# A change to a kernel

A Trainium2 kernel in Tile. Each change is traced through the code before it is run; then its result is given, and at the end why.

## The inputs

From the reference program:

~~~python
kernel_name = 'mk_adaln_d1_jaxref_r4_9c84b6'
~~~

The reference program's inputs, by name, type and shape:

~~~text
L0_attn_X: float32 [4, 512, 512]
L0_attn_W_in: float32 [1536, 512]
L0_attn_b_in: float32 [1536]
L0_attn_W_out: float32 [512, 512]
L0_attn_b_out: float32 [512]
L0_ffn_gate_w: float32 [64, 512]
L0_ffn_gu_w: float32 [64, 256, 512]
L0_ffn_dp_w: float32 [64, 512, 128]
L0_ffn_sh_gate_w: float32 [128, 512]
L0_ffn_sh_up_w: float32 [128, 512]
L0_ffn_sh_down_w: float32 [512, 128]
L0_ffn_sh_gate1_w: float32 [1, 512]
L0_c: float32 [4, 512]
L0_wmod: float32 [512, 3072]
~~~

## The kernel

This version passes the check below. Parts that the changes do not touch are left out, as marked.

~~~python
from contextlib import ExitStack
import concourse.bass as bass
from concourse import mybir
from concourse.masks import make_identity
from concourse._compat import with_exitstack
F32 = mybir.dt.float32
FR = mybir.dt.float32r
F16 = mybir.dt.float16
BF = mybir.dt.bfloat16
I32 = mybir.dt.int32
U32 = mybir.dt.uint32
AF = mybir.ActivationFunctionType
ALU = mybir.AluOpType
AX = mybir.AxisListType
PSUM = bass.MemoryType.PSUM
DRAM = bass.MemoryType.DRAM
P = 128
D = 512
KC = 4
NT = 2048
NB = 4
NE = 64
ROW = 528
CAPS = [384] * 4 + [336] * 4 + [304] * 8 + [288] * 8 + [272] * 8 + [256] * 32
@with_exitstack
def adaln_block_kernel(ctx, tc, A, out, caps=CAPS, dbg=None):
    nc = tc.nc
    V, S, G, T = nc.vector, nc.scalar, nc.gpsimd, nc.tensor
    dma = nc.sync.dma_start
    dram = ctx.enter_context(tc.tile_pool(name="dram", bufs=1, space=DRAM))
    keep = ctx.enter_context(tc.tile_pool(name="keep", bufs=1))
    rows_d = [dram.tile([NB, D], F32, name=f"rows{j}") for j in range(6)]
    base_d = dram.tile([NT, D], F32, name="base_d")
    x1_d = dram.tile([NT, D], F32, name="x1_d")
    xs_d = dram.tile([NT, D], F32, name="xs_d")
    table = dram.tile([NT + P, ROW], F32, name="table")
    acc = [dram.tile([NT + P, D], F32, name=f"acc{j}") for j in range(2)]
    ident = keep.tile([P, P], F32, name="ident")
    make_identity(nc, ident)
    ones = keep.tile([P, 1], F32, name="ones")
    V.memset(ones, 1.0)
# ... lines 42 to 63 stand in the diff
    pad_row = keep.tile([P, 1], F32, name="pad_row")
    V.tensor_scalar(pad_row, iota_p, float(NT + 1), None, ALU.add)
    er_f = keep.tile([P, NE], F32, name="er_f")
    er_i = keep.tile([1, NE], I32, name="er_i")
    caps_f = keep.tile([P, NE], F32, name="caps_f")
    dma(caps_f, A["caps"].broadcast_to([P, NE]))
    olist = keep.tile([P, 2, NE], F32, name="olist")
    nov = keep.tile([1, 1], I32, name="nov")
    turn_f = keep.tile([P, 1], F32, name="turn_f")
    V.memset(turn_f, 0.0)
    idx = keep.tile([P, 3, NE], I32, name="idx")
# ... lines 75 to 81 stand in the diff
    def mm3(ps, pairs):
        n = len(pairs)
        for i, (lh, ll, rh, rl) in enumerate(pairs):
# ... lines 85 to 99 stand in the diff
        def staged(nm, src):
            t = big.tile([P, KC, D], F32, name=nm, tag="big")
# ... lines 102 to 115 stand in the diff
            return staged(f"wm{j}", A["wmod"][:, j * D:(j + 1) * D])
        def mod_part(j, wm):
            ps = pm.tile([P, D], F32, name=f"psm{j}", tag="pm")[:NB]
            for k in range(KC):
# ... lines 120 to 128 stand in the diff
            V.scalar_tensor_tensor(ab, sg, -1.0, ab, ALU.add, ALU.mult)
            return ab
        ms = [mod_load(0), mod_load(1)]
        x_pre = {}
        def load_x(t):
            x = wk.tile([P, D], F32, name=f"x{t}", tag="x", bufs=4)
            dma(x, A["X"][t * P:(t + 1) * P])
            x_pre[t] = x
        for t in range(4):
            load_x(t)
        ps = mod_part(0, ms[0])
        V.tensor_copy(sa_r, ps)
        ps = mod_part(1, ms[1])
        V.tensor_scalar(ca_r, ps, 1.0, None, ALU.add)
        pc = pm.tile([P, 2, KC, NB], F32, name="pc", tag="pm")
        for i, r in enumerate((sa_r, ca_r)):
# ... lines 145 to 160 stand in the diff
            V.tensor_tensor(ca_r, ga, ca_r, ALU.mult)
            dma(rows_d[0], ca_r)
            V.tensor_tensor(sa_r, sa_r, bo4, ALU.add)
# ... lines 164 to 173 stand in the diff
        OH = W.tile([P, KC, D], FR, name="OH")
        OL = W.tile([P, KC, D], FR, name="OL")
        gH = W.tile([P, KC, 65], FR, name="gH")
        gL = W.tile([P, KC, 65], FR, name="gL")
        def w_out():
# ... lines 179 to 188 stand in the diff
            G.tensor_tensor(a, tv, cst[:, 0:1].broadcast_to([P, 2, P]), ALU.mult)
            s = wk.tile([P, 2, P], F32, name="rs" + nm, tag="rs")
            G.tensor_tensor(s[:, 0], tv[:, 1], cst[:, 1], ALU.mult)
            G.tensor_tensor(s[:, 1], tv[:, 0], cst[:, 2], ALU.mult)
            G.tensor_tensor(tv, a, s, ALU.add)
        hs, rg, kvs, qs, ac, h2s, th, rl, pos, sel = {}, {}, {}, {}, {}, {}, {}, {}, {}, {}
        def h_prep(b, u):
            mv = sm.tile([P, 2, 2], F32, name=f"mv{b}{u}", tag="mv")
            xs = []
            for i in range(2):
                t = b * 4 + u * 2 + i
                if t not in x_pre:
                    load_x(t)
                x = x_pre[t]
                bs = sm.tile([P, 6], F32, name=f"bs{t}", tag="bs")
                V.bn_stats(bs, x)
                V.bn_aggr(mv[:, i], bs)
                xs.append(x)
            ve = sm.tile([P, 2], F32, name=f"ve{b}{u}", tag="ve")
            V.tensor_scalar(ve, mv[:, :, 1], 1e-5, None, ALU.add)
            rs = sm.tile([P, 2], F32, name=f"rstd{b}{u}", tag="rstd")
            G.tensor_tensor(rs, ve, mhalf[:, :2], ALU.pow)
            hH, hL = hs[b, u] = pair(f"h{b}{u}")
            ns = []
            for i in range(2):
                t = b * 4 + u * 2 + i
                n = wk.tile([P, D], F32, name=f"n{t}", tag="n")
                V.tensor_scalar(n, xs[i], mv[:, i, 0:1], rs[:, i:i + 1], ALU.subtract, ALU.mult)
                ns.append(n)
            for kk in range(2):
                ps = pt.tile([P, 2, 256], F32, name=f"psh{b}{u}{kk}", tag="pt")
                hf = wk.tile([P, 2, 256], F32, name=f"hf{b}{u}{kk}", tag="hf")
                for q in range(2):
                    k = kk * 2 + q
                    for i in range(2):
                        T.transpose(ps[:, q, i * P:(i + 1) * P], ns[i][:, k * P:(k + 1) * P], ident)
                    S.activation(hf[:, q], ps[:, q], AF.Identity, scale=col[:, 1, k, b:b + 1], bias=col[:, 0, k, b:b + 1])
                split(hH[:, kk * 2:kk * 2 + 2], hL[:, kk * 2:kk * 2 + 2], hf, S, V)
            if (b, u) != (0, 0):
                residual(b, u, xs, ns)
            return b, u, xs, ns
        def residual(b, u, xs, ns):
            if b not in rg:
                rg[b] = row(0, b), row(1, b)
            rg1, rg0 = rg[b]
            for i in range(2):
# ... lines 235 to 243 stand in the diff
            hH, hL = hs[b, i // 2]
            tsl = slice(i % 2 * P, i % 2 * P + P)
            jsl = slice(j * D, (j + 1) * D)
            mm3(ps, [(hH[:, k, tsl], hL[:, k, tsl], WH[:, k, jsl], WL[:, k, jsl]) for k in range(KC)])
            return ps
        def qkv(b, i):
            cst = wk.tile([P, 3, P], F32, name=f"cst{b}{i}", tag="cst")
            dma(cst, A["rot"][i * P:(i + 1) * P])
            kt = wk.tile([P, D], F32, name=f"kt{b}{i}", tag="kt")
            V.tensor_tensor(kt, proj(b, i, 1), b_in[:, D:2 * D], ALU.add)
            rope(kt, cst, f"k{b}{i}")
            vt = wk.tile([P, D], F32, name=f"vt{b}{i}", tag="vt")
            V.tensor_tensor(vt, proj(b, i, 2), b_in[:, 2 * D:], ALU.add)
            sq = wk.tile([P, D], BF, name=f"sq{b}{i}", tag="sq", bufs=1)
            ss = sm.tile([P, 1], F32, name=f"ss{b}{i}", tag="ss")
            S.activation(sq, kt, AF.Square, accum_out=ss)
            sc = sm.tile([P, 1], F32, name=f"sc{b}{i}", tag="sc")
            V.tensor_scalar(sc, ss, 1e-24, None, ALU.max)
            rn = sm.tile([P, 1], F32, name=f"rn{b}{i}", tag="rn")
            G.tensor_tensor(rn, sc, mhalf[:, :1], ALU.pow)
            if i == 0:
                kvs[b] = wk.tile([P, D], F32, name=f"kvs{b}", tag="kvs", bufs=1)
# ... lines 266 to 272 stand in the diff
                psa = pm.tile([P, KC], F32, name=f"psa{b}", tag="pm")
                for k in range(KC):
                    T.matmul(psa[:, k:k + 1], kvs[b][:, k * P:(k + 1) * P], ones, start=True, stop=True)
                ac[b] = sm.tile([P, KC], F32, name=f"ac{b}", tag="ac")
                V.tensor_copy(ac[b], psa)
        def out_proj(b, u):
            t0 = b * 4 + u * 2
            nm = f"{b}{u}"
            yH, yL = pair(f"y{nm}")
            for kk in range(2):
                ps = pt.tile([P, 2, 256], F32, name=f"psy{nm}{kk}", tag="pt")
                for q in range(2):
                    k = kk * 2 + q
                    for i in range(2):
                        T.transpose(ps[:, q, i * P:(i + 1) * P], qs[b, u * 2 + i][:, k * P:(k + 1) * P], ident)
                    S.activation(yH[:, k], ps[:, q], AF.Copy, scale=ac[b][:, k:k + 1])
                    V.scalar_tensor_tensor(yL[:, k], ps[:, q], ac[b][:, k:k + 1], yH[:, k].bitcast(F32), ALU.mult, ALU.subtract)
            if u == 0:
                rl[b] = row(2, b), row(3, b), row(4, b)
            rga, rcb, rsb = rl[b]
            for i in range(2):
                t = t0 + i
# ... lines 295 to 303 stand in the diff
                dma(x1_d[t * P:(t + 1) * P], x1)
                bs = sm.tile([P, 6], F32, name=f"bt{t}", tag="bs")
                V.bn_stats(bs, x1)
                m2 = sm.tile([P, 2], F32, name=f"m2{t}", tag="m2")
                V.bn_aggr(m2, bs)
                v2 = sm.tile([P, 1], F32, name=f"v2{t}", tag="v2")
                V.tensor_scalar(v2, m2[:, 1:2], 1e-5, None, ALU.add)
                r2 = sm.tile([P, 1], F32, name=f"r2{t}", tag="r2")
                G.tensor_tensor(r2, v2, mhalf[:, :1], ALU.pow)
                mr = sm.tile([P, 1], F32, name=f"mr{t}", tag="mr")
                V.scalar_tensor_tensor(mr, m2[:, 0:1], -1.0, r2, ALU.mult, ALU.mult)
                S.activation(x1, x1, AF.Identity, scale=r2, bias=mr)
                G.tensor_tensor(x1, x1, rcb, ALU.mult)
                G.tensor_tensor(x1, x1, rsb, ALU.add)
        def route(b, u):
            t0 = b * 4 + u * 2
            nm = f"{b}{u}"
            tH, tL = pair(f"t{nm}")
            for kk in range(2):
                ps = pt.tile([P, 2, 256], F32, name=f"pst{nm}{kk}", tag="pt")
                for q in range(2):
                    k = kk * 2 + q
                    for i in range(2):
                        T.transpose(ps[:, q, i * P:(i + 1) * P], h2s[t0 + i][:, k * P:(k + 1) * P], ident)
# ... lines 328 to 334 stand in the diff
                T.transpose(pl[:, i], lt[:, i * P:(i + 1) * P], ident[:65, :65])
            lg = sm.tile([P, 2, 65], F32, name=f"lg{nm}", tag="lg", bufs=2)
            S.copy(lg, pl)
# ... lines 338 to 344 stand in the diff
                mp = sm.tile([P, NE], F32, name=f"mp{nm}{i}", tag="mp", bufs=2)
                V.match_replace(mp, m8[:, i], lg[:, i, :NE], -3.0e38)
                V.tensor_tensor(sl[:, i], mp, lg[:, i, :NE], ALU.not_equal)
            V.tensor_copy(eid_all[:, bsl], i8)
            ex = sm.tile([P, 2, 8], F32, name=f"ex{nm}", tag="ex")
            V.tensor_tensor(ex, m8, m8[:, :, 0:1].broadcast_to([P, 2, 8]), ALU.subtract)
            S.activation(ex, ex, AF.Exp)
            es = sm.tile([P, 2], F32, name=f"es{nm}", tag="es")
            V.tensor_reduce(es, ex, AX.X, ALU.add)
            V.reciprocal(es, es)
            V.tensor_tensor(w_all[:, bsl], ex, es[:, :, None].broadcast_to([P, 2, 8]), ALU.mult)
            for t in (t0, t0 + 1):
                S.copy(h2s[t][:, D:D + 8], eid_all[:, t])
                S.copy(h2s[t][:, D + 8:D + 16], w_all[:, t])
                dma(table[t * P:(t + 1) * P], h2s[t])
            sg = sm.tile([P, 2], F32, name=f"sgt{nm}", tag="sgt")
            S.activation(sg, lg[:, :, 64], AF.Exp, scale=-1.0)
            V.tensor_scalar(sg, sg, 1.0, None, ALU.add)
            V.reciprocal(sg_all[:, bsl], sg)
            ps_ = pos[b, u] = sm.tile([P, 2, NE], F32, name=f"pos{nm}", tag="pos", bufs=4)
            for i in range(2):
                pp = pm.tile([P, 2, NE], F32, name=f"pp{nm}{i}", tag="pm")
                T.matmul(pp[:, 0], upper, sl[:, i], start=True, stop=True)
                T.matmul(pp[:, 1], onesh, sl[:, i], start=True, stop=True)
                V.tensor_tensor(ps_[:, i], pp[:, 0], cnt, ALU.add)
                V.tensor_tensor(cnt, pp[:, 1], cnt, ALU.add)
# ... lines 371 to 401 stand in the diff
        late = h_prep(0, 0)
        w_in(0)
        scratch_rows()
        residual(*late)
        qkv(0, 0)
        qkv(0, 1)
        h_prep(0, 1)
        w_out()
        qkv(0, 2)
        late_rows()
# ... lines 412 to 418 stand in the diff
            dma(a.rearrange("(a p) d -> p a d", p=P), zt[:, None, :D].broadcast_to([P, 17, D]))
        for b in range(NB):
            n = b + 1
            more = n < NB
            if more:
                qkv(n, 0)
            out_proj(b, 0)
            if more:
                qkv(n, 1)
                if n + 1 < NB:
                    h_prep(n + 1, 0)
            if b:
                place(b - 1, 1)
            route(b, 0)
            out_proj(b, 1)
            if more:
                qkv(n, 2)
            route(b, 1)
            if more:
                qkv(n, 3)
                if n + 1 < NB:
# ... lines 440 to 466 stand in the diff
        pso = pm.tile([P, 2], F32, name="pso", tag="pm")
# ... lines 468 to 489 stand in the diff
        V.tensor_copy(tT, pst)
# ... lines 491 to 506 stand in the diff
        V.memset(zf, 0.0)
        for j in range(2):
            V.tensor_copy(inH[j], zf)
            V.tensor_copy(inL[j], zf)
        c2.enter_context(tc.manual_schedule(engines={mybir.EngineType.SP, mybir.EngineType.PE}))
        def weights(src, nm):
            raw = wp.tile([P, 1536], F32, name=f"raw{nm}", tag="raw")
            dma(raw, src)
            wH = wp.tile([P, 1536], FR, name=f"wH{nm}", tag="wH", bufs=3)
            wL = wp.tile([P, 1536], FR, name=f"wL{nm}", tag="wL", bufs=3)
            split(wH, wL, raw, S, V)
            return wH, wL
        class Unit:
            def __init__(self, nm, cap, par):
                self.nm, self.cap, self.par = nm, cap, par
                self.rows = [min(P, cap - j * P) for j in range((cap + P - 1) // P)]
            def load(self):
                self.g = [ep.tile([P, ROW], F32, name=f"g{self.nm}{j}", tag="g", bufs=8) for j in range(len(self.rows))]
                self.fetch()
            def turn(self):
                nm, g = self.nm, self.g
                self.hH = ep.tile([P, KC, 384], FR, name=f"ehH{nm}", tag="hH", bufs=3)
                self.hL = ep.tile([P, KC, 384], FR, name=f"ehL{nm}", tag="hL", bufs=3)
                for j, R in enumerate(self.rows):
                    ps = pt.tile([P, KC, P], F32, name=f"pe{nm}{j}", tag="pt")
                    for k in range(KC):
                        T.transpose(ps[:, k, :R], g[j][:R, k * P:(k + 1) * P], ident[:R, :R])
                    split(self.hH[:, :, j * P:j * P + R], self.hL[:, :, j * P:j * P + R], ps[:, :, :R], S, V)
# ... lines 535 to 543 stand in the diff
                sil = ep.tile([P, 384], F32, name=f"esil{nm}", tag="sil")
                S.activation(sil[:, :cap], pgs[0][:, :cap], AF.Silu)
                V.tensor_tensor(sil[:, :cap], sil[:, :cap], pgs[1][:, :cap], ALU.mult)
                split(inH[self.par][:, :cap], inL[self.par][:, :cap], sil[:, :cap], S, V)
            def down(self):
# ... lines 549 to 555 stand in the diff
                    self.store(j, o)
        class Shared(Unit):
            def __init__(self, u):
                super().__init__(f"s{u}", 256, u % 2)
                self.u = u
            def fetch(self):
                for j in range(2):
                    t = self.u * 2 + j
                    dma(self.g[j][:, :D], table[t * P:(t + 1) * P, :D])
                if self.u == 0:
                    Shared.w = weights(A["ws"], "s")
                if self.u % 2 == 0:
                    Shared.gb = ep.tile([P, D], F32, name=f"gb{self.u}", tag="gb")
                    dma(Shared.gb, rows_d[5][self.u // 2:self.u // 2 + 1].broadcast_to([P, D]))
                self.row = Shared.gb
            def weigh(self):
                pass
            def ws(self, j):
                return sg_all[:, self.u * 2 + j:self.u * 2 + j + 1]
            def store(self, j, o):
                t = self.u * 2 + j
                x1 = ep.tile([P, D], F32, name=f"sx{t}", tag="sx")
                dma(x1, x1_d[t * P:(t + 1) * P])
                G.tensor_tensor(o, o, self.row, ALU.mult)
                G.tensor_tensor(x1, x1, o, ALU.add)
                dma(xs_d[t * P:(t + 1) * P], x1)
        class Routed(Unit):
            tick = 0
# ... lines 584 to 588 left out
            def fetch(self):
                e = nc.sync.value_load(er_i[:1, self.r:self.r + 1], min_val=0, max_val=NE - 1)
                self.w = weights(A["wp"][bass.ds(e, 1)].rearrange("o p n -> (o p) n"), self.nm)
                for j, R in enumerate(self.rows):
                    G.indirect_dma_start(out=self.g[j][:R], out_offset=None, in_=table, in_offset=self.rows_of(j),
                                         bounds_check=NT + P - 1, oob_is_err=True)
            def weigh(self):
                self.wt = ep.tile([P, 3], F32, name=f"ws{self.r}", tag="ws", bufs=4)
                for j, R in enumerate(self.rows):
                    jk = ep.tile([P, 8], F32, name=f"jk{self.r}{j}", tag="jk")
                    V.scalar_tensor_tensor(jk[:R], self.g[j][:R, D:D + 8], er_f[:R, self.r:self.r + 1],
                                           self.g[j][:R, D + 8:D + 16], ALU.is_equal, ALU.mult, accum_out=self.wt[:R, j:j + 1])
            def ws(self, j):
                return self.wt[:self.rows[j], j:j + 1]
            def store(self, j, o):
                G.indirect_dma_start(out=acc[Routed.tick], out_offset=self.rows_of(j), in_=o[:self.rows[j]], in_offset=None,
                                     bounds_check=NT + P - 1, oob_is_err=True, compute_op=ALU.add)
                Routed.tick ^= 1
        units = [Shared(u) for u in range(8)] + [Routed(r) for r in range(NE)]
        n = len(units)
        for i in range(-3, n + 1):
            if 0 <= i + 3 < n:
                units[i + 3].load()
            if 0 <= i < n:
                units[i].up()
            if 0 <= i + 2 < n:
                units[i + 2].turn()
            if 0 <= i - 1 < n:
                units[i - 1].down()
# ... lines 618 to 626 stand in the diff
            V.tensor_scalar(here, iota_e, turn_f, None, ALU.is_equal)
            pick = op.tile([P, 2], F32, name="pick")
            jk = op.tile([P, NE], F32, name="ojk")
            for j in range(2):
                V.scalar_tensor_tensor(jk, here, 1.0, olist[:, j], ALU.mult, ALU.mult, accum_out=pick[:, j:j + 1])
            V.tensor_scalar(turn_f, turn_f, 1.0, None, ALU.add)
            ei = op.tile([1, 1], I32, name="ei")
            V.tensor_copy(ei, pick[:1, :1])
            e = nc.sync.value_load(ei[:1, :1], min_val=0, max_val=NE - 1)
            raw = op.tile([P, 1536], F32, name="oraw")
            dma(raw, A["wp"][bass.ds(e, 1)].rearrange("o p n -> (o p) n"))
            wH = op.tile([P, 1536], FR, name="owH")
            wL = op.tile([P, 1536], FR, name="owL")
            split(wH, wL, raw, S, V)
            for u in range(8):
                hH = o2.tile([P, KC, 256], FR, name=f"ohH{u}", tag="ohH")
                hL = o2.tile([P, KC, 256], FR, name=f"ohL{u}", tag="ohL")
                for j in range(2):
                    t = u * 2 + j
                    g = o2.tile([P, D], F32, name=f"og{t}", tag="og")
                    dma(g, table[t * P:(t + 1) * P, :D])
                    ps = pt.tile([P, KC, P], F32, name=f"ope{t}", tag="pt")
                    for k in range(KC):
                        T.transpose(ps[:, k], g[:, k * P:(k + 1) * P], ident)
# ... lines 651 to 657 stand in the diff
                sil = o2.tile([P, 256], F32, name=f"osil{u}", tag="osil")
                S.activation(sil, pgs[0], AF.Silu)
                V.tensor_tensor(sil, sil, pgs[1], ALU.mult)
                iH = o2.tile([P, 256], FR, name=f"oiH{u}", tag="oiH")
                iL = o2.tile([P, 256], FR, name=f"oiL{u}", tag="oiL")
                split(iH, iL, sil, S, V)
# ... lines 664 to 677 stand in the diff
        for b in range(NB):
            gb = fp.tile([P, D], F32, name=f"gbf{b}", tag="gb", bufs=2)
            dma(gb, rows_d[5][b:b + 1].broadcast_to([P, D]))
            for i in range(4):
                sl = slice((b * 4 + i) * P, (b * 4 + i + 1) * P)
                a0 = fp.tile([P, D], F32, name=f"a0{b}{i}", tag="a0")
                dma(a0, acc[0][sl])
                a1 = fp.tile([P, D], F32, name=f"a1{b}{i}", tag="a1")
                dma(a1, acc[1][sl])
                x1 = fp.tile([P, D], F32, name=f"xf{b}{i}", tag="xf")
                dma(x1, xs_d[sl])
                V.tensor_tensor(a0, a0, a1, ALU.add)
                V.tensor_tensor(a0, a0, gb, ALU.mult)
                V.tensor_tensor(a0, a0, x1, ALU.add)
                nc.scalar.dma_start(out[sl], a0)
def _lay_out(x, caps=CAPS):
    import numpy as np
    f = np.float32
    perm = np.concatenate([np.arange(0, 256, 2), np.arange(1, 256, 2), np.arange(256, 512)])
    perm3 = np.concatenate([perm, perm + 512, perm + 1024])
    inv = (f(1.0) / f(10000.0) ** (np.arange(0, 256, 2, dtype=f) / f(256))).astype(f)
    ang = np.arange(512, dtype=f)[:, None] * inv[None, :]
    rot = np.stack([np.cos(ang), -np.sin(ang), np.sin(ang)], axis=1).astype(f)
    gu, dp = x["L0_ffn_gu_w"], x["L0_ffn_dp_w"]
    gu = gu.transpose(0, 2, 1).reshape(64, 4, 128, 256).transpose(0, 2, 1, 3).reshape(64, 128, 1024)
    a = {
        "X": x["L0_attn_X"].reshape(2048, 512),
        "WinT": x["L0_attn_W_in"][perm3].T,
        "b_in": x["L0_attn_b_in"][perm3][None],
        "WoutT": x["L0_attn_W_out"].T[perm],
        "b_out": x["L0_attn_b_out"][None],
        "gT": np.concatenate([x["L0_ffn_gate_w"], x["L0_ffn_sh_gate1_w"]]).T,
        "ws": np.concatenate([np.concatenate([x["L0_ffn_sh_gate_w"], x["L0_ffn_sh_up_w"]]).T.reshape(4, 128, 256)
                              .transpose(1, 0, 2).reshape(128, 1024), x["L0_ffn_sh_down_w"].T], axis=1),
        "wp": np.concatenate([gu, dp.transpose(0, 2, 1)], axis=2),
        "cT": x["L0_c"].T,
# ... lines 714 to 718 left out
def kernel(**inputs):
# ... lines 720 to 730 left out
    return r.results[0]["out"].reshape(NB, 512, D)
~~~

## The check

Each version is built for the chip and then run in the instruction-level simulator with its race detector on. The run must end, and the outputs must be finite and agree with the reference within bounds. A version can fail by a data race, a semaphore race, a deadlock, NaN or inf, wrong values, a read of memory that it has not written, or a refusal by the build. The simulator fills memory that was never written with NaN and refuses most reads of bytes that still belong to an earlier tile. Tile gives a tile its slot at its first write; tiles of one tag take their slots in the order in which the code first writes them, while other ready work may be reordered; a deadlock over slots is found when the kernel is built. The race detector takes semaphore waits and drains, with what follows from them, as order. Queue order serves between TensorE's matmuls and transposes, except in the row-tile case below; on another engine it does not order a compute instruction's write after an earlier compute instruction's read, whatever the distance. It also counts as data races, when nothing orders them, two engines on one PSUM bank and 32-partition quadrant, reads included; two matmuls from different row tiles of one tiling mode into one bank and quadrant; and two Pool instructions in which different Q7 cores both read or both write the same 16 partitions, the cores being counted from each operand's start partition. A wait on an engine's compute instruction covers its earlier compute instructions. Most reads of SBUF or PSUM bytes last written under another tensor's name are refused, padding included.

## Change 1, to the kernel above

~~~diff
--- before.py
+++ after.py
@@ -42,22 +42,27 @@
     mhalf = keep.tile([P, 2], F32, name="mhalf")
     V.memset(mhalf, -0.5)
     iota_e = keep.tile([P, NE], F32, name="iota_e")
-    iota_h = keep.tile([P, 192], F16, name="iota_h")
+    iota_r = keep.tile([P, P], F16, name="iota_r")
     iota_p = keep.tile([P, 1], F32, name="iota_p")
+    lo_code = keep.tile([P, P, 8], F16, name="lo_code")
+    hi_code = keep.tile([P, 3, NE, 8], F16, name="hi_code")
+    cnt = keep.tile([P, NE], F32, name="cnt")
     with tc.tile_pool(name="ini", bufs=1) as ini:
-        it = ini.tile([P, 192], I32, name="it")
-        G.iota(it, [[1, 192]], base=0, channel_multiplier=0)
-        V.tensor_copy(iota_h, it)
-        V.tensor_copy(iota_e, it[:, :NE])
+        it = ini.tile([P, 3, NE, 8], I32, name="it")
+        G.iota(it.rearrange("p a b c -> p (a b c)")[:, :P], [[1, P]], base=0, channel_multiplier=0)
+        V.tensor_copy(iota_r, it.rearrange("p a b c -> p (a b c)")[:, :P])
+        V.tensor_copy(iota_e, it.rearrange("p a b c -> p (a b c)")[:, :NE])
+        V.tensor_copy(lo_code, iota_r[:, :, None].broadcast_to([P, P, 8]))
+        G.iota(it, [[1, 3], [-32, NE], [0, 8]], base=32 * (NE - 1), channel_multiplier=0)
+        V.tensor_copy(hi_code, it)
         ip = ini.tile([P, 1], I32, name="ip")
         G.iota(ip, [[1, 1]], base=0, channel_multiplier=1)
         V.tensor_copy(iota_p, ip)
+    V.tensor_scalar(cnt, iota_e, -4096.0, 4096.0 * (NE - 1), ALU.mult, ALU.add)
     upper = keep.tile([P, P], F16, name="upper")
-    V.tensor_scalar(upper, iota_h[:, :P], iota_p, None, ALU.is_gt)
+    V.tensor_scalar(upper, iota_r, iota_p, None, ALU.is_gt)
     onesh = keep.tile([P, P], F16, name="onesh")
     V.memset(onesh, 1.0)
-    cnt = keep.tile([P, NE], F32, name="cnt")
-    V.memset(cnt, 0.0)
     pe = keep.tile([P, 1], F32, name="pe")
     V.tensor_scalar(pe, iota_p, 63.5, -64.0, ALU.is_gt, ALU.mult)
     V.tensor_tensor(pe, pe, iota_p, ALU.add)
@@ -75,7 +80,7 @@
     sg_all = keep.tile([P, 16], F32, name="sg_all")
     eid_all = keep.tile([P, 16, 8], F32, name="eid_all")
     w_all = keep.tile([P, 16, 8], F32, name="w_all")
-    p_all = keep.tile([P, 16, 8], F32, name="p_all")
+    key_all = keep.tile([P, 16, 8], I32, name="key_all")
     def split(hi, lo, src, he, le):
         (S.copy if he is S else he.tensor_copy)(hi, src)
         le.tensor_tensor(lo, src, hi.bitcast(F32), ALU.subtract)
@@ -85,15 +90,17 @@
             T.matmul(ps, lh, rh, start=i == 0, stop=False)
             T.matmul(ps, lh, rl, start=False, stop=False)
             T.matmul(ps, ll, rh, start=False, stop=i == n - 1)
+    pq = ctx.enter_context(tc.tile_pool(name="pq", bufs=4, space=PSUM))
+    pt = ctx.enter_context(tc.tile_pool(name="pt", bufs=2, space=PSUM))
+    pm = ctx.enter_context(tc.tile_pool(name="pm", bufs=2, space=PSUM))
     with ExitStack() as c1:
         W = c1.enter_context(tc.tile_pool(name="weights", bufs=1))
-        wk = c1.enter_context(tc.tile_pool(name="work", bufs=2))
+        tk = c1.enter_context(tc.tile_pool(name="tail", bufs=2))
         sm = c1.enter_context(tc.tile_pool(name="small", bufs=3))
         big = c1.enter_context(tc.tile_pool(name="big", bufs=5))
-        pq = c1.enter_context(tc.tile_pool(name="pq", bufs=3, space=PSUM))
-        pt = c1.enter_context(tc.tile_pool(name="pt", bufs=2, space=PSUM))
-        pm = c1.enter_context(tc.tile_pool(name="pm", bufs=2, space=PSUM))
-        pT = c1.enter_context(tc.tile_pool(name="pT", bufs=1, space=PSUM))
+        front = c1.enter_context(ExitStack())
+        WB = front.enter_context(tc.tile_pool(name="front1", bufs=1, side="right"))
+        wk = front.enter_context(tc.tile_pool(name="front2", bufs=2, side="right"))
         def pair(nm):
             t = big.tile([P, 2, KC, 256], FR, name=nm, tag="big")
             return t[:, 0], t[:, 1]
@@ -102,14 +109,14 @@
             dma(t, src.rearrange("(k p) n -> p k n", p=P))
             return t
         def row(j, b):
-            r = W.tile([P, D], F32, name=f"row{j}_{b}", tag=f"row{j}")
+            r = (WB if j < 2 else W).tile([P, D], F32, name=f"row{j}_{b}", tag=f"row{j}")
             dma(r, rows_d[j][b:b + 1].broadcast_to([P, D]))
             return r
-        cT = W.tile([P, KC, NB], F32, name="cT")
+        cT = WB.tile([P, KC, NB], F32, name="cT")
         dma(cT, A["cT"].rearrange("(k p) b -> p k b", p=P))
-        cs = W.tile([P, KC, NB], F32, name="cs")
+        cs = WB.tile([P, KC, NB], F32, name="cs")
         S.activation(cs, cT, AF.Silu)
-        col = W.tile([P, 2, KC, NB], F32, name="col")
+        col = WB.tile([P, 2, KC, NB], F32, name="col")
         sa_r = wk.tile([NB, D], F32, name="sa_r", tag="kt")
         ca_r = wk.tile([NB, D], F32, name="ca_r", tag="vt")
         def mod_load(j):
@@ -120,9 +127,9 @@
                 T.matmul(ps, cs[:, k], wm[:, k], start=k == 0, stop=k == KC - 1)
             return ps
         def clamp(ps, nm):
-            sg = wk.tile([NB, D], F32, name="sg" + nm, tag="base")
+            sg = wk.tile([NB, D], F32, name="sg" + nm, tag="q1")
             V.tensor_scalar(sg, ps, 0.0, 2.0, ALU.is_ge, ALU.mult)
-            ab = wk.tile([NB, D], F32, name="ab" + nm, tag="base")
+            ab = wk.tile([NB, D], F32, name="ab" + nm, tag="q1")
             V.tensor_copy(ab, ps)
             V.scalar_tensor_tensor(ab, ab, -1.0, ab, ALU.mult, ALU.max)
             V.tensor_scalar(ab, ab, 0.25, None, ALU.max)
@@ -145,16 +152,16 @@
             for k in range(KC):
                 T.transpose(pc[:, i, k], r[:, k * P:(k + 1) * P], ident[:NB, :NB])
         V.tensor_copy(col, pc)
-        WH = W.tile([P, KC, 3 * D], FR, name="WH")
-        WL = W.tile([P, KC, 3 * D], FR, name="WL")
-        b_in = W.tile([P, 3 * D], F32, name="b_in")
+        WH = WB.tile([P, KC, 3 * D], FR, name="WH")
+        WL = WB.tile([P, KC, 3 * D], FR, name="WL")
+        b_in = WB.tile([P, 3 * D], F32, name="b_in")
         def w_in(j):
             jsl = slice(j * D, (j + 1) * D)
             raw = staged(f"wi{j}", A["WinT"][:, jsl])
             for k in range(KC):
                 split(WH[:, k, jsl], WL[:, k, jsl], raw[:, k], S, V)
         def scratch_rows():
-            bo4 = wk.tile([NB, D], F32, name="bo4", tag="q1")
+            bo4 = wk.tile([NB, D], F32, name="bo4", tag="vt")
             dma(bo4, A["b_out"].broadcast_to([NB, D]))
             ga = clamp(mod_part(2, mod_load(2)), "a")
             dma(rows_d[2], ga)
@@ -164,10 +171,10 @@
             V.tensor_tensor(sa_r, sa_r, ga, ALU.mult)
             dma(rows_d[1], sa_r)
         def late_rows():
-            r = wk.tile([NB, D], F32, name="r3", tag="q1")
+            r = wk.tile([NB, D], F32, name="r3", tag="n")
             V.tensor_copy(r, mod_part(3, mod_load(3)))
             dma(rows_d[4], r)
-            r = wk.tile([NB, D], F32, name="r4", tag="q1")
+            r = wk.tile([NB, D], F32, name="r4", tag="n")
             V.tensor_scalar(r, mod_part(4, mod_load(4)), 1.0, None, ALU.add)
             dma(rows_d[3], r)
             dma(rows_d[5], clamp(mod_part(5, mod_load(5)), "b"))
@@ -179,10 +186,10 @@
             raw = staged("wo", A["WoutT"])
             for k in range(KC):
                 split(OH[:, k], OL[:, k], raw[:, k], S, V)
-            raw = wk.tile([P, KC, 65], F32, name="graw", tag="q2", bufs=1)
+            raw = wk.tile([P, KC, 65], F32, name="graw", tag="hf")
             dma(raw, A["gT"].rearrange("(k p) n -> p k n", p=P))
             split(gH, gL, raw, S, V)
-        accT = pT.tile([P, 192], F32, name="accT")
+        accT = pq.tile([P, 3, NE], F32, name="accT", tag="pq")
         def rope(t, cst, nm):
             a = wk.tile([P, 2, P], F32, name="ra" + nm, tag="ra")
             tv = t[:, :256].rearrange("p (a d) -> p a d", a=2)
@@ -235,9 +242,8 @@
                 t = b * 4 + u * 2 + i
                 q1 = wk.tile([P, D], F32, name=f"q1{t}", tag="q1")
                 G.tensor_tensor(q1, xs[i], rg0, ALU.add)
-                q2 = wk.tile([P, D], F32, name=f"q2{t}", tag="q2", bufs=1)
-                G.tensor_tensor(q2, ns[i], rg1, ALU.mult)
-                G.tensor_tensor(q1, q1, q2, ALU.add)
+                G.tensor_tensor(ns[i], ns[i], rg1, ALU.mult)
+                G.tensor_tensor(q1, q1, ns[i], ALU.add)
                 dma(base_d[t * P:(t + 1) * P], q1)
         def proj(b, i, j):
             ps = pq.tile([P, D], F32, name=f"ps{j}{b}{i}", tag="pq")
@@ -266,7 +272,7 @@
             V.scalar_tensor_tensor(vt if i else kvs[b], kt, rn, vt, ALU.mult, ALU.mult)
             if i:
                 G.tensor_tensor(kvs[b], kvs[b], vt, ALU.add)
-            qt = qs[b, i] = wk.tile([P, D], F32, name=f"qt{b}{i}", tag="qt", bufs=5)
+            qt = qs[b, i] = tk.tile([P, D], F32, name=f"qt{b}{i}", tag="qt", bufs=4)
             V.tensor_tensor(qt, proj(b, i, 0), b_in[:, :D], ALU.add)
             rope(qt, cst, f"q{b}{i}")
             if i == 3:
@@ -295,9 +301,9 @@
                 tsl = slice(i * P, (i + 1) * P)
                 ps = pq.tile([P, D], F32, name=f"pso{t}", tag="pq")
                 mm3(ps, [(yH[:, k, tsl], yL[:, k, tsl], OH[:, k], OL[:, k]) for k in range(KC)])
-                base = wk.tile([P, D], F32, name=f"base{t}", tag="base")
+                base = tk.tile([P, D], F32, name=f"base{t}", tag="base")
                 dma(base, base_d[t * P:(t + 1) * P])
-                h2 = h2s[t] = wk.tile([P, ROW], F32, name=f"h2{t}", tag="h2", bufs=4)
+                h2 = h2s[t] = tk.tile([P, ROW], F32, name=f"h2{t}", tag="h2", bufs=4)
                 x1 = h2[:, :D]
                 V.tensor_tensor(x1, ps, rga, ALU.mult)
                 V.tensor_tensor(x1, x1, base, ALU.add)
@@ -328,7 +334,7 @@
                 split(tH[:, kk * 2:kk * 2 + 2], tL[:, kk * 2:kk * 2 + 2], ps, S, V)
             psl = pm.tile([P, 256], F32, name=f"psl{nm}", tag="pm")
             mm3(psl[:65], [(gH[:, k], gL[:, k], tH[:, k], tL[:, k]) for k in range(KC)])
-            lt = wk.tile([65, 256], F32, name=f"lt{nm}", tag="lt", bufs=1)
+            lt = tk.tile([65, 256], F32, name=f"lt{nm}", tag="lt", bufs=1)
             S.copy(lt, psl[:65])
             pl = pm.tile([P, 2, 65], F32, name=f"pl{nm}", tag="pm")
             for i in range(2):
@@ -338,7 +344,7 @@
             bsl = slice(t0, t0 + 2)
             m8 = sm.tile([P, 2, 8], F32, name=f"m8{nm}", tag="m8")
             i8 = sm.tile([P, 2, 8], U32, name=f"i8{nm}", tag="i8")
-            sl = sel[b, u] = sm.tile([P, 2, NE], F16, name=f"sel{nm}", tag="sel")
+            sl = sel[b, u] = sm.tile([P, 2, NE], F16, name=f"sel{nm}", tag="sel", bufs=4)
             for i in range(2):
                 V.max(m8[:, i], lg[:, i, :NE])
                 V.max_index(i8[:, i], m8[:, i], lg[:, i, :NE])
@@ -371,31 +377,29 @@
         def place(b, u):
             t0 = b * 4 + u * 2
             nm = f"{b}{u}"
-            bsl = slice(t0, t0 + 2)
-            junk = sm.tile([P, NE], F32, name=f"junk{nm}", tag="junk", bufs=2)
-            for i in range(2):
-                for k in range(8):
-                    t = t0 + i
-                    V.scalar_tensor_tensor(junk, iota_e, eid_all[:, t, k:k + 1], pos[b, u][:, i], ALU.is_equal, ALU.mult,
-                                           accum_out=p_all[:, t, k:k + 1])
-            pi = sm.tile([P, 2, 8], I32, name=f"pi{nm}", tag="pi")
-            V.tensor_copy(pi, p_all[:, bsl])
-            V.tensor_scalar(pi, pi, 127, None, ALU.bitwise_and)
-            lof = sm.tile([P, 2, 8], F32, name=f"lof{nm}", tag="lof")
-            V.tensor_copy(lof, pi)
-            hif = sm.tile([P, 2, 8], F32, name=f"hif{nm}", tag="hif")
-            V.tensor_tensor(hif, p_all[:, bsl], lof, ALU.subtract)
-            V.scalar_tensor_tensor(hif, hif, 0.5, eid_all[:, bsl], ALU.mult, ALU.add)
+            k8 = sm.tile([P, 2, 8], F32, name=f"k8{nm}", tag="k8")
+            for i in range(2):
+                ky = sm.tile([P, NE], F32, name=f"ky{nm}{i}", tag="mp", bufs=2)
+                V.tensor_tensor(ky, pos[b, u][:, i], sel[b, u][:, i], ALU.mult)
+                V.max(k8[:, i], ky)
+            ka = key_all[:, t0:t0 + 2]
+            V.tensor_copy(ka, k8)
+            ki = sm.tile([P, 2, 2, 8], I32, name=f"ki{nm}", tag="ki")
+            V.tensor_scalar(ki[:, 0], ka, 127, None, ALU.bitwise_and)
+            V.tensor_scalar(ki[:, 1], ka, 7, None, ALU.logical_shift_right)
+            kh = sm.tile([P, 2, 2, 8], F16, name=f"kh{nm}", tag="kh")
+            V.tensor_copy(kh, ki)
             for i in range(2):
                 t = t0 + i
                 tok = sm.tile([P, 1], F32, name=f"tok{t}", tag="tok")
                 V.tensor_scalar(tok, iota_p, float(t * P + 1), None, ALU.add)
+                ol = sm.tile([P, P, 8], F16, name=f"ol{t}", tag="ol", bufs=1)
+                V.tensor_tensor(ol, lo_code, kh[:, 0, i, None].broadcast_to([P, P, 8]), ALU.is_equal)
+                S.activation(ol, ol, AF.Copy, scale=tok)
+                oh = sm.tile([P, 3 * NE, 8], F16, name=f"oh{t}", tag="oh", bufs=1)
+                V.tensor_tensor(oh, hi_code.rearrange("p a b c -> p (a b) c"), kh[:, 1, i, None].broadcast_to([P, 3 * NE, 8]), ALU.is_equal)
                 for k in range(8):
-                    oh = sm.tile([P, 192], F16, name=f"oh{t}{k}", tag="oh", bufs=4)
-                    V.tensor_scalar(oh, iota_h, hif[:, i, k:k + 1], None, ALU.is_equal)
-                    ol = sm.tile([P, P], F16, name=f"ol{t}{k}", tag="ol", bufs=4)
-                    V.tensor_scalar(ol, iota_h[:, :P], lof[:, i, k:k + 1], tok, ALU.is_equal, ALU.mult)
-                    T.matmul(accT, ol, oh, start=t == 0 and k == 0, stop=t == 15 and k == 7)
+                    T.matmul(accT.rearrange("p a b -> p (a b)"), ol[:, :, k], oh[:, :, k], start=t == 0 and k == 0, stop=t == 15 and k == 7)
         w_in(1)
         w_in(2)
         dma(b_in, A["b_in"].broadcast_to([P, 3 * D]))
@@ -412,7 +416,7 @@
         h_prep(1, 0)
         qkv(0, 3)
         h_prep(1, 1)
-        zt = wk.tile([P, ROW], F32, name="zt", tag="zt", bufs=1)
+        zt = tk.tile([P, ROW], F32, name="zt", tag="h2", bufs=4)
         tc.keep_in_program_order(V.memset(zt, 0.0))
         dma(table[NT:], zt)
         for a in acc:
@@ -440,27 +444,29 @@
                     h_prep(n + 1, 1)
             place(b, 0)
         place(NB - 1, 1)
-        key = sm.tile([P, NE], F32, name="key", tag="junk", bufs=2)
+        key = sm.tile([P, NE], F32, name="key", tag="mp", bufs=2)
+        V.scalar_tensor_tensor(cnt, iota_e, 4096.0, cnt, ALU.mult, ALU.add)
+        V.tensor_scalar(cnt, cnt, 4096.0 * (NE - 1), None, ALU.subtract)
         V.scalar_tensor_tensor(key, cnt, 64.0, iota_e, ALU.mult, ALU.subtract)
-        mine = sm.tile([P, NE], F32, name="mine", tag="junk", bufs=2)
+        mine = sm.tile([P, NE], F32, name="mine", tag="mp", bufs=2)
         V.tensor_scalar(mine, iota_e, pe, None, ALU.is_equal)
-        kc = sm.tile([P, 1], F32, name="kc", tag="ss")
+        kc = sm.tile([P, 1], F32, name="kc", tag="f1")
         V.scalar_tensor_tensor(mine, mine, 1.0, key, ALU.mult, ALU.mult, accum_out=kc)
-        rank = sm.tile([P, 1], F32, name="rank", tag="sc")
+        rank = sm.tile([P, 1], F32, name="rank", tag="f2")
         V.tensor_scalar(mine, key, kc, None, ALU.is_gt, ALU.add, accum_out=rank)
-        perm = sm.tile([P, NE], F16, name="perm", tag="oh", bufs=4)
-        V.tensor_scalar(perm, iota_h[:, :NE], rank, None, ALU.is_equal)
-        peb = sm.tile([P, P], F16, name="peb", tag="ol", bufs=4)
+        perm = sm.tile([P, NE], F16, name="perm", tag="fo", bufs=3)
+        V.tensor_scalar(perm, iota_r[:, :NE], rank, None, ALU.is_equal)
+        peb = sm.tile([P, P], F16, name="peb", tag="fl", bufs=3)
         V.tensor_scalar(peb, onesh, pe, None, ALU.mult)
         pse = pm.tile([P, NE], F32, name="pse", tag="pm")
         T.matmul(pse, peb[:NE], perm[:NE], start=True, stop=True)
         V.tensor_copy(er_f, pse)
         V.tensor_copy(er_i, pse[:1])
-        cape = sm.tile([P, NE], F32, name="cape", tag="junk", bufs=2)
-        cap1 = sm.tile([P, 1], F32, name="cap1", tag="ss")
+        cape = sm.tile([P, NE], F32, name="cape", tag="mp", bufs=2)
+        cap1 = sm.tile([P, 1], F32, name="cap1", tag="f1")
         V.scalar_tensor_tensor(cape, perm, 1.0, caps_f, ALU.mult, ALU.mult, accum_out=cap1)
         V.tensor_scalar(cape, key, kc, None, ALU.is_equal)
-        nk = sm.tile([P, 1], F32, name="nk", tag="sc")
+        nk = sm.tile([P, 1], F32, name="nk", tag="f2")
         V.scalar_tensor_tensor(cape, cape, 1.0, cnt, ALU.mult, ALU.mult, accum_out=nk)
         ov = sm.tile([P, 1], F16, name="ov", tag="tok")
         V.tensor_tensor(ov, nk, cap1, ALU.is_gt)
@@ -468,22 +474,22 @@
         T.matmul(pso[:, 0:1], upper[:NE], ov[:NE], start=True, stop=True)
         T.matmul(pso[:, 1:2], onesh[:NE], ov[:NE], start=True, stop=True)
         V.tensor_copy(nov, pso[:1, 1:2])
-        orank = sm.tile([P, 1], F32, name="orank", tag="ac")
+        orank = sm.tile([P, 1], F32, name="orank", tag="f3")
         V.tensor_copy(orank, pso[:, 0:1])
-        operm = sm.tile([P, NE], F16, name="operm", tag="oh", bufs=4)
-        V.tensor_scalar(operm, iota_h[:, :NE], orank, None, ALU.is_equal)
+        operm = sm.tile([P, NE], F16, name="operm", tag="fo", bufs=3)
+        V.tensor_scalar(operm, iota_r[:, :NE], orank, None, ALU.is_equal)
         V.tensor_tensor(operm, operm, ov.broadcast_to([P, NE]), ALU.mult)
-        capb = sm.tile([P, P], F16, name="capb", tag="ol", bufs=4)
+        capb = sm.tile([P, P], F16, name="capb", tag="fl", bufs=3)
         V.tensor_scalar(capb, onesh, cap1, None, ALU.mult)
         psv = pm.tile([P, 2, NE], F32, name="psv", tag="pm")
         T.matmul(psv[:, 0], peb[:NE], operm[:NE], start=True, stop=True)
         T.matmul(psv[:, 1], capb[:NE], operm[:NE], start=True, stop=True)
         V.tensor_copy(olist, psv)
-        ident_h = sm.tile([P, P], F16, name="ident_h", tag="ol", bufs=4)
+        ident_h = sm.tile([P, P], F16, name="ident_h", tag="fl", bufs=3)
         V.tensor_copy(ident_h, ident)
-        th = sm.tile([P, 192], F16, name="th", tag="oh", bufs=4)
-        V.tensor_copy(th, accT)
-        tT = wk.tile([NE, 3, P], F16, name="tT", tag="rs")
+        th = sm.tile([P, 192], F16, name="th", tag="fo", bufs=3)
+        V.tensor_copy(th, accT.rearrange("p a b -> p (a b)"))
+        tT = sm.tile([NE, 3, P], F16, name="tT", tag="fz", bufs=1)
         pst = pt.tile([NE, 3, P], F16, name="pst", tag="pt")
         for j in range(3):
             T.transpose(pst[:, j], th[:, j * NE:(j + 1) * NE], ident_h)
@@ -491,16 +497,13 @@
         psi = pm.tile([P, 3, NE], F32, name="psi", tag="pm")
         for j in range(3):
             T.matmul(psi[:, j], tT[:, j], perm[:NE], start=True, stop=True)
-        zi = wk.tile([P, 3, NE], F32, name="zi", tag="ra")
+        zi = sm.tile([P, 3, NE], F32, name="zi", tag="fz", bufs=1)
         V.tensor_scalar(zi, psi, 0.0, pad_row, ALU.is_equal, ALU.mult)
         V.scalar_tensor_tensor(idx, psi, -1.0, zi, ALU.add, ALU.add)
     with ExitStack() as c2:
         wp = c2.enter_context(tc.tile_pool(name="ew", bufs=2))
         ep = c2.enter_context(tc.tile_pool(name="ep", bufs=2))
         fix = c2.enter_context(tc.tile_pool(name="fix", bufs=1))
-        pt = c2.enter_context(tc.tile_pool(name="ept", bufs=2, space=PSUM))
-        pg = c2.enter_context(tc.tile_pool(name="epg", bufs=2, space=PSUM))
-        pd = c2.enter_context(tc.tile_pool(name="epd", bufs=2, space=PSUM))
         inH = [fix.tile([P, 384], FR, name=f"inH{j}") for j in range(2)]
         inL = [fix.tile([P, 384], FR, name=f"inL{j}") for j in range(2)]
         zf = fix.tile([P, 384], F32, name="zf")
@@ -535,9 +538,10 @@
                 self.weigh()
             def up(self):
                 nm, cap, (wH, wL) = self.nm, self.cap, self.w
+                one = pq.tile([P, 2, 256], F32, name=f"pg{nm}", tag="pq") if cap <= 256 else None
                 pgs = []
                 for q in range(2):
-                    ps = pg.tile([P, 384], F32, name=f"pg{nm}{q}", tag=f"pg{q}")
+                    ps = pq.tile([P, D], F32, name=f"pg{nm}{q}", tag="pq") if one is None else one[:, q]
                     mm3(ps[:, :cap], [(wH[:, k * 256 + q * P:k * 256 + q * P + P], wL[:, k * 256 + q * P:k * 256 + q * P + P],
                                        self.hH[:, k, :cap], self.hL[:, k, :cap]) for k in range(KC)])
                     pgs.append(ps)
@@ -549,7 +553,7 @@
                 wH, wL = self.w
                 iH, iL = inH[self.par], inL[self.par]
                 for j, R in enumerate(self.rows):
-                    ps = pd.tile([P, D], F32, name=f"pd{self.nm}{j}", tag="pd")
+                    ps = pm.tile([P, D], F32, name=f"pd{self.nm}{j}", tag="pm")
                     mm3(ps, [(iH[:, j * P:j * P + P], iL[:, j * P:j * P + P], wH[:, 1024:], wL[:, 1024:])])
                     o = ep.tile([P, D], F32, name=f"eo{self.nm}{j}", tag="eo", bufs=4)
                     S.activation(o[:R], ps[:R], AF.Copy, scale=self.ws(j))
@@ -618,9 +622,6 @@
     with ExitStack() as c4:
         op = c4.enter_context(tc.tile_pool(name="ov", bufs=1))
         o2 = c4.enter_context(tc.tile_pool(name="ov2", bufs=2))
-        pt = c4.enter_context(tc.tile_pool(name="opt", bufs=2, space=PSUM))
-        pg = c4.enter_context(tc.tile_pool(name="opg", bufs=1, space=PSUM))
-        pd = c4.enter_context(tc.tile_pool(name="opd", bufs=2, space=PSUM))
         n = nc.values_load(nov[:1, :1], min_val=0, max_val=NE)
         with tc.For_i(0, n, 1):
             here = op.tile([P, NE], F32, name="here")
@@ -651,7 +652,7 @@
                     split(hH[:, :, j * P:(j + 1) * P], hL[:, :, j * P:(j + 1) * P], ps, S, V)
                 pgs = []
                 for q in range(2):
-                    ps = pg.tile([P, 256], F32, name=f"opg{u}{q}", tag=f"pg{q}")
+                    ps = pq.tile([P, 256], F32, name=f"opg{u}{q}", tag="pq")
                     mm3(ps, [(wH[:, k * 256 + q * P:k * 256 + q * P + P], wL[:, k * 256 + q * P:k * 256 + q * P + P],
                               hH[:, k], hL[:, k]) for k in range(KC)])
                     pgs.append(ps)
@@ -664,14 +665,21 @@
                 for j in range(2):
                     t = u * 2 + j
                     past = o2.tile([P, 8], F32, name=f"past{t}", tag="past")
-                    V.tensor_scalar(past, p_all[:, t], pick[:, 1:2], None, ALU.is_ge)
-                    V.tensor_tensor(past, past, w_all[:, t], ALU.mult)
-                    wo = o2.tile([P, 1], F32, name=f"wo{t}", tag="wo")
-                    V.scalar_tensor_tensor(past, eid_all[:, t], pick[:, 0:1], past, ALU.is_equal, ALU.mult, accum_out=wo)
-                    ps = pd.tile([P, D], F32, name=f"opd{t}", tag="pd")
+                    wo = o2.tile([P, 2], F32, name=f"wo{t}", tag="wo")
+                    V.scalar_tensor_tensor(past, eid_all[:, t], pick[:, 0:1], w_all[:, t], ALU.is_equal, ALU.mult, accum_out=wo[:, 0:1])
+                    ki = o2.tile([P, 2, 8], I32, name=f"oki{t}", tag="oki")
+                    V.tensor_scalar(ki[:, 0], key_all[:, t], 4095, None, ALU.bitwise_and)
+                    V.tensor_scalar(ki[:, 1], key_all[:, t], 12, None, ALU.logical_shift_right)
+                    kf = o2.tile([P, 2, 8], F32, name=f"okf{t}", tag="okf")
+                    V.tensor_copy(kf, ki)
+                    V.tensor_scalar(kf[:, 1], kf[:, 1], -1.0, float(NE - 1), ALU.mult, ALU.add)
+                    V.tensor_scalar(kf[:, 0], kf[:, 0], pick[:, 1:2], None, ALU.is_ge)
+                    V.scalar_tensor_tensor(past, kf[:, 1], pick[:, 0:1], kf[:, 0], ALU.is_equal, ALU.mult, accum_out=wo[:, 1:2])
+                    V.tensor_tensor(wo[:, 0:1], wo[:, 0:1], wo[:, 1:2], ALU.mult)
+                    ps = pm.tile([P, D], F32, name=f"opd{t}", tag="pm")
                     mm3(ps, [(iH[:, j * P:(j + 1) * P], iL[:, j * P:(j + 1) * P], wH[:, 1024:], wL[:, 1024:])])
                     o = o2.tile([P, D], F32, name=f"oo{t}", tag="oo")
-                    S.activation(o, ps, AF.Copy, scale=wo)
+                    S.activation(o, ps, AF.Copy, scale=wo[:, 0:1])
                     G.dma_start(acc[0][t * P:(t + 1) * P], o, accum_op=ALU.add)
     with ExitStack() as c3:
         fp = c3.enter_context(tc.tile_pool(name="fin", bufs=4))
~~~

### Trace

1. Hunks in order.
 - Constants: `iota_h` becomes `iota_r`; `lo_code`, `hi_code` and a biased `cnt` are added; `it` grows.
 - `p_all` becomes int32 `key_all`.
 - PSUM: `pq` (4), `pt` (2), `pm` (2) move to kernel scope; `pT`, `ept`, `epg`, `epd`, `opt`, `opg`, `opd` go.
 - SBUF: `tail`, plus right-side `front1`, `front2`; tags `q2`, `zt`, `junk` go; `clamp`, `bo4`, `r3`, `r4`, `graw` change tags; `qt` drops from 5 to 4 buffers; `sel` rises to 4.
 - `accT` takes tag `pq`; `residual` works in place on `ns[i]`.
 - `place` is rewritten around packed keys; `ol` and `oh` have one buffer.
 - Tail: bias removed, tags `f1`, `f2`, `f3`, `fo`, `fl`, `fz`.
 - Experts: one bank for both halves when cap <= 256. Overflow: weight rebuilt from `key_all`.

2. PSUM. 4 + 2 + 2 = 8 banks, all of PSUM. Before, phase one used 3+2+2+1 = 8. The largest tile is `[P, D]` F32 = 2048 B, one bank. `accT` is 768 B and holds one `pq` slot from its first matmul in `place(0, 0)` until `V.tensor_copy(th, accT...)`; three slots remain for `proj` and `pso`, as before. Does its early `tile()` call pin a slot out of order? The slot comes at the first write, so no.

3. SBUF in phase one, bytes per partition, each tile rounded to 32 B.
 - keep: ident 512, iota_e 256, iota_r 256, lo_code 2048, hi_code 3072, cnt/upper/onesh 768, er_f/er_i/caps_f 768, olist 512, idx 768, sg_all 64, three 512 B tables 1536, seven small ones 224: 10784.
 - weights: OH, OL 16384, gH, gL 2112, three rows 6144: 24640.
 - front1: WH, WL 49152, b_in 6144, two rows 4096, small 256: 59648.
 - tail: qt 8192, base 4096, h2 8448, lt 1024: 21760.
 - front2: kt, vt, q1, n, hf 20480, x 8192, ra 2048, rs 2048, cst 3072, sq 1024, kvs 2048: 38912.
 - big: 40960.
 - small: 32 B tags 19 x 96 = 1824, m8/i8/ex/k8 768, ki 384, kh 192, lg 1088, mp 512, pos 2048, sel 1024, ol 2048, oh 3072, fo 1152, fl 768, fz 768.

4. The small pool needs a recount of its 96 B tags: mv, bs, ve, rstd, ss, sc, rn, ac, m2, v2, r2, mr, es, sgt, tok, f1, f2, f3 are 18, hence 1728, and the pool is 15552. Total: 10784 + 24640 + 59648 + 21760 + 38912 + 40960 + 15552 = 212256. The Trainium skill's SBUF page gives 224 KiB less 16 KiB, that is 212992. It fits with a few hundred bytes left. Any builder reservation above that is not visible; the printed sum closes inside the limit.

5. `qt` with 4 buffers. At b=0, `qs[0, 0..3]` hold all four slots when `qkv(1, 0)` asks for the fifth, and the first reader that frees one is the transpose in `out_proj(0, 0)`, later in the code. Is this a cycle? Those transposes need `pt` slots, and `qkv(1, 0)` takes none; their `yH` pair is from `big`, behind `h11`, already written in `h_prep(1, 1)`. `ac[0]` comes from `qkv(0, 3)`. None depends on `qt10`. PE is not under manual schedule here, so this ready work goes ahead. After both `kk` trips `qt00` is free. `qkv(1, 1)` follows `out_proj(0, 0)` and `qkv(1, 2)` follows `out_proj(0, 1)`. The only program-order pin, `V.memset(zt, 0.0)`, comes while only four `qt` tiles exist. No cycle.

6. Other tags. `bo4` takes the second `vt` slot beside `ca_r`; both end in `scratch_rows`. `clamp` uses two `q1` slots before `q100` (the first residual's tile, named `q10`). `r3`, `r4` use `n` after `h_prep(0, 1)` has finished with it, while `late`'s tiles ended at `residual(*late)`. `zt` takes an `h2` slot, and three remain for the first pair. `fo` holds perm, operm, th; `fl` holds peb, capb, ident_h. `fz` has one slot: `tT` is last read by the `psi` matmuls, and `zi` is written from `psi`, so the order already exists. `cape` takes the slot of `mine`, while `key` stays live in the other.

7. `residual` in place: `G.tensor_tensor(ns[i], ns[i], rg1, ALU.mult)` follows the transposes that read `ns[i]`; Tile tracks that write-after-read. For (0, 0) the residual is later still. Both Pool operations cover the same partitions on the same cores.

8. Key values. `cnt` starts at 4096*(63-e): e=0 gives 258048, e=63 gives 0. `ky` is `pos` times the 0/1 selection; at most 258048+2047 = 260095, below 2^24, so exact in fp32. `V.max` gives eight values. Does expert 63 at position 0, with key 0, get lost among the unselected zeros? Its key equals those zeros, so the eighth value is still 0 and decodes to it. Low part: `& 127`; high part: key>>7 = 32*(63-e) + pos>>7, at most 2031, exact in F16.

9. `hi_code` by its iota: a - 32e + 2016. a=0,e=0 gives 2016; a=2,e=63 gives 2. It matches the high part for pos < 384; pos>>7 of 3 to 15 stays inside the 32-wide band and matches nothing, so overflow is dropped. Flattened, a*64+e is the old column order. `kh[:, 0, i, None]` is [P, 1, 8], broadcast over codes.

10. `ol` is scaled by `tok`, at most 2048, exact in F16. `ol[:, :, k]` is [P, 128] at step 8 and `oh[:, :, k]` is [P, 192]; both take partitions from dim 0. The order of k differs from `eid_all`, but each k only adds one slot and pairs its own high and low parts. Start at t=0,k=0, stop at t=15,k=7. With one buffer, the next V write waits for the eight matmuls, which need nothing from it.

11. Bias removal: 4096e + 4096(63-e) + n - 258048 = n. Ranking and `nk` then see plain counts. `cnt` is last needed biased in `route(3, 1)`, earlier in dependence order.

12. Expert bank sharing: `one[:, 0]` gets a complete group, then `one[:, 1]` starts. The PSUM page says `first_mm` clears bits over the whole bank, not data; group 0 has no matmul left and PE is held in program order. `S.activation` reads half 0, then V reads half 1 with `sil` as input, so the reads of the bank are ordered; Tile's bank tracking puts both after PE. Caps above 256 take two banks of four, released by ACT and VectorE work that needs no later PE slot.

13. Overflow: `wo[:, 0:1]` is the weight of the matching expert; `kf` decodes key&4095 and 63-(key>>12), and `wo[:, 1:2]` is 1 only for that expert with position >= cap. The product equals the old sum, since experts are distinct per token. Key 0 decodes to (63, 0) and fails `is_ge`. All bytes of `ki`, `kf`, `wo` are written before they are read. `pgs` takes two of four `pq` slots per trip.

14. Weighing: no wrong value, unordered access or slot cycle was found. The tightest places are the few hundred bytes left in step 4 and the first write of `qt10`, closed by the transposes in `out_proj(0, 0)` being independent of it. The riskiest new access is the second group in the shared bank, closed by group 0 ending before `one[:, 1]` starts. A pass is expected, with a build refusal over space or slots as the remaining risk.

Verdict before the run: it passes the check (chance of passing: 82 in 100).

### Result

The version passed the check.

## Why change 1 passed

A near version deadlocked:

~~~text
DeadlockException: Deadlock detected!
Tile tok3_1845 (needed by I-1846, InstTensorScalarPtr from kernel.py::395) is waiting for a slot of tag 'tok' of pool 'small' (bufs=3); all of that tag's slots are held by tok0_1508, tok1_1523, tok2_1830.
Tile bo4_267 (needed by I-268, InstDMACopy from kernel.py::165) is waiting for a slot of tag 'n' of pool 'front2' (bufs=2); all of that tag's slots are held by n0_233, n1_235.
Tile x4_603 (needed by I-604, InstDMACopy from kernel.py::142) is waiting for a slot of tag 'x' of pool 'front2' (bufs=4); all of that tag's slots are held by x0_162, x1_164, x2_166, x3_168.
[cut]
~~~

From that version to this one:

~~~diff
--- before.py
+++ after.py
@@ -162,5 +162,5 @@
                 split(WH[:, k, jsl], WL[:, k, jsl], raw[:, k], S, V)
         def scratch_rows():
-            bo4 = wk.tile([NB, D], F32, name="bo4", tag="n")
+            bo4 = wk.tile([NB, D], F32, name="bo4", tag="vt")
             dma(bo4, A["b_out"].broadcast_to([NB, D]))
             ga = clamp(mod_part(2, mod_load(2)), "a")
~~~

The easiest place to break is where `bo4` gets its slot. `late = h_prep(0, 0)` writes `n0` and `n1`, and they stay live until `residual(*late)`, which comes after `scratch_rows()`. That residual last reads them in `G.tensor_tensor(q1, q1, ns[i], ALU.add)`, and `q1` there already holds `rg0`, the row loaded from `rows_d[1]`. `scratch_rows` fills `rows_d[1]` only after `V.tensor_tensor(sa_r, sa_r, bo4, ALU.add)`.

With tag `n` (two buffers), `bo4` waits for `n0` or `n1`, these wait for the residual, and the residual waits for `bo4`. The message names exactly this: `bo4_267` waiting, slots held by `n0_233, n1_235`. The waits of `x4_603` and `tok3_1845` are likely consequences.

With tag `vt`, only `ca_r` holds one of two slots. `bo4` takes the other, and the first `vt00` is written in `qkv(0, 0)`, after both have had their last use.

In the kernel before the change `bo4` had tag `q1` and was used before the first residual. Here `clamp` takes `q1` for `sg` and `ab`, so with `bo4` left on `q1` the first write of `ab` would have to wait for the add of `bo4` into `sa_r`. That add does not need `ga`, so this alone closes no cycle (not run).

The deciding rule, slots given at first write in code order within a tag, is stated by the check. The near version gave no program, so nothing reached a chip.

The trace in hindsight. The forecast was right. Step 6 decided it: "`bo4` takes the second `vt` slot beside `ca_r`; both end in `scratch_rows`" is the line that holds, though it did not ask which tags would close a cycle.

Step 3 said "19 x 96 = 1824"; step 4 recounted it rightly as 18 and 1728. Step 3's keep list adds to the stated 10784. The total 212256 recounts.

Step 6 said "`clamp` uses two `q1` slots before `q100`". That holds for call "a" only; call "b" runs in `late_rows`, after the first residual, harmlessly.

The pass settles the doubts over the few hundred bytes and the fifth `qt` tile.

To carry over. When a change moves a scratch tile to another pool tag, list the tiles of that tag live at its first write, and check that they do not hold all of its slots while each waits, even through a DRAM row, for the result the scratch tile feeds.
